# A change to a kernel

A Trainium2 kernel in raw Bass. Each change is traced through the code before it is run; then its result is given, and at the end why.

## The inputs

The reference program's inputs, by name, type and shape:

~~~text
x: float32 [8, 64, 256]
ctx_1024: float32 [8, 256, 256]
mask_Bx1xSxS2_ff1: float32 [8, 1, 64, 256]
L0_xattn_qkv_w: float32 [768, 256]
L0_xattn_qkv_b: float32 [768]
L0_xattn_sa_out_w: float32 [256, 256]
L0_xattn_sa_out_b: float32 [256]
L0_xattn_in_proj_w: float32 [768, 256]
L0_xattn_in_proj_b: float32 [768]
L0_xattn_mha_out_w: float32 [256, 256]
L0_xattn_mha_out_b: float32 [256]
L0_xattn_lin1_w: float32 [1024, 256]
L0_xattn_lin1_b: float32 [1024]
L0_xattn_lin2_w: float32 [256, 1024]
L0_xattn_lin2_b: float32 [256]
L0_xattn_ln1_g: float32 [256]
L0_xattn_ln1_b: float32 [256]
L0_xattn_ln2_g: float32 [256]
L0_xattn_ln2_b: float32 [256]
L0_xattn_ln3_g: float32 [256]
L0_xattn_ln3_b: float32 [256]
L0_attn_Wq: float32 [256, 256]
L0_attn_Wk: float32 [256, 256]
L0_attn_Wv: float32 [256, 512]
L0_attn_Wg: float32 [256, 512]
L0_attn_Wo: float32 [512, 256]
L0_attn_gn_weight: float32 [128]
L0_ffn_W1: float32 [256, 1024]
L0_ffn_b1: float32 [1024]
L0_ffn_W2: float32 [1024, 256]
L0_ffn_b2: float32 [256]
L0_ffn_ln_gamma: float32 [256]
L0_ffn_ln_beta: float32 [256]
L0_ffn_Wr: float32 [256, 8]
L0_ffn_br: float32 [8]
L1_xattn_Wq: float32 [16, 256, 16]
L1_xattn_bq: float32 [16, 16]
L1_xattn_Wk: float32 [16, 256, 16]
L1_xattn_bk: float32 [16, 16]
L1_xattn_Wv: float32 [16, 256, 16]
L1_xattn_bv: float32 [16, 16]
L1_xattn_Wo: float32 [256, 256]
L1_xattn_bo: float32 [256]
L1_attn_Wq: float32 [1024, 256]
L1_attn_Wk: float32 [1024, 256]
L1_attn_Wv: float32 [1024, 256]
L1_attn_Wo: float32 [256, 1024]
L1_attn_rel_emb: float32 [32, 16]
L1_ffn_gate_w: float32 [12, 256]
L1_ffn_expert_bias: float32 [12]
L1_ffn_w1: float32 [8, 512, 256]
L1_ffn_w2: float32 [8, 256, 512]
~~~

## The kernel

This version passes the check below. Parts that the changes do not touch are left out, as marked.

~~~python
from contextlib import ExitStack
import numpy as np
import concourse.bass as bass
from concourse import mybir
F32 = mybir.dt.float32
F32R = mybir.dt.float32r
BF16 = mybir.dt.bfloat16
U16 = mybir.dt.uint16
I32 = mybir.dt.int32
U32 = mybir.dt.uint32
ALU = mybir.AluOpType
ACT = mybir.ActivationFunctionType
AX = mybir.AxisListType
P = 128
NB, SQ, SK, D = 8, 64, 256, 256
T = NB * SQ
NT = T // P
NH = 2
# ... lines 19 to 21 left out
NSTEP1, NSTEP2 = 15, 16
# ... lines 23 to 38 left out
def job_order():
# ... lines 40 to 106 left out
    for h in H:
        for f in range(4):
            out.append(("c1", 0, h, f))
# ... lines 110 to 114 left out
    out.extend([("c2", 0, h) for h in H])
    out.extend([("c1", 1, h, f) for h in H for f in range(4)])
    out.extend([("c2", 1, h) for h in H])
# ... lines 118 to 152 left out
def _build(nc, A, out, ctx):
    def sb(name, shape, dt=F32):
        return ctx.enter_context(nc.sbuf_tensor(name, shape, dt))
    sems = {}
    def S(name):
        if name not in sems:
            sems[name] = ctx.enter_context(nc.semaphore(name))
        return sems[name]
    JOBS = {name: (i % 8, i // 8) for i, name in enumerate(job_order())}
    psum = ctx.enter_context(nc.psum_tensor("psum", [P, 8, 512], F32))
    full = [S(f"bank{b}_full") for b in range(8)]
    free = [S(f"bank{b}_free") for b in range(8)]
    def region(stack, suffix, dt):
        def one(name, *shape):
            return stack.enter_context(nc.sbuf_tensor(name + suffix, [P, *shape], dt))
        return (one("FV", 2, T),
# ... lines 169 to 171 left out
                one("RC", 8192),
                one("CTX", 2, NB * SK))
    with ExitStack() as earlier:
        FV, FK, BIG, RB, RC, CTX = region(earlier, "", F32)
    FVr, FKr, BIGr, RBr, RCr, CTXr = region(ctx, "_r", F32R)
    X = sb("X", [P, NT, D])
    Z = sb("Z", [P, NT, D])
    Y = sb("Y", [P, NT, D])
# ... lines 180 to 182 left out
    VB = sb("VB", [P, 2, 2, D])
    QD = sb("QD", [P, 2, 2, 8, SQ])
    PR = sb("PR", [P, 4, 512])
    PT = sb("PT", [P, 4, 512])
# ... lines 187 to 207 left out
    eps = sb("eps", [P, 1])
    sm = sb("sm", [P, 256])
    cnt = sb("cnt", [P, 8])
    cur = sb("cur", [P, 8])
    cand = sb("cand", [P, 8])
    kleft = sb("kleft", [P, 8])
# ... lines 214 to 220 stand in the diff
    signs = sb("signs", [P, 1])
    bound = sb("bound", [P, 8])
    lgt = sb("lgt", [P, 4, 12])
    m8 = sb("m8", [P, 4, 8])
    i8 = sb("i8", [P, 4, 8], U32)
# ... lines 226 to 228 left out
    bp_row = sb("bp_row", [P, D])
    bp_col = sb("bp_col", [P, 8])
    def part(region, at, *shape):
        n = int(np.prod(shape))
        v = region[:, at:at + n]
        if len(shape) == 2:
            v = v.rearrange("p (a b) -> p a b", a=shape[0])
        if len(shape) == 3:
            v = v.rearrange("p (a b c) -> p a b c", a=shape[0], b=shape[1])
# ... lines 238 to 244 left out
    c_w1 = [part(RC, 0, 2, 1024), part(RC, 4096, 2, 1024)]
    c_w2 = [part(RC, 2048, 8, 256), part(RC, 6144, 8, 256)]
    d_wq, d_wk, d_wv, d_wo = (part(RA, 512 * i, 2, 256) for i in range(4))
    d_mask = part(RB, 0, NB, SK)
    e_raw = [RC[:, 2048 * i:2048 * i + 2048] for i in range(4)]
# ... lines 250 to 263 left out
    f_act = [part(RC, 4096 + 2048 * i, 4, T) for i in range(2)]
    a_hid = part(BIG, 0, 8, T)
    b_v, b_g = part(BIG, 0, NT, 512), part(BIG, 2048, NT, 512)
    b_sq = QD[:].rearrange("p a c h n -> p (a c h n)").rearrange("p (t n) -> p t n", t=NT)
    b_o, b_ot = part(RA, 2048, NT, 512), part(RA, 4608, 4, T)
    c_hid = [part(BIG, 0, 8, T), part(BIG, 4096, 8, T)]
    e_q = [part(BIG, 0, 8, HT), part(CTX[:].rearrange("p k n -> p (k n)"), 2048, 8, HT)]
    e_k = [part(BIG, 2048, 8, HT), part(RA, 0, 8, HT)]
    e_v = part(BIG, 4096, 2, 1024)
    f_hid = [[part(BIGr, 4096 * i + 2048 * j, 4, T) for j in range(2)] for i in range(2)]
    inv_diag = {"a": FK[:].rearrange("p k n -> p (k n)").rearrange("p (a j n) -> p a j n", a=2, j=4),
# ... lines 275 to 280 stand in the diff
    def col(name, i):
        return cols[:, COL_AT[name] + i:COL_AT[name] + i + 1]
    def bank(name):
        return psum[:, JOBS[name][0], :]
    def over(ap, n):
        return ap.unsqueeze(1).to_broadcast([ap.shape[0], n, ap.shape[1]])
    def each(ap, n):
        return ap.unsqueeze(2).to_broadcast([ap.shape[0], ap.shape[1], n])
# ... lines 289 to 296 left out
    def taken(name):
        return free[JOBS[name][0]]
    def finished(eng, name):
        b, u = JOBS[name]
        eng.wait_ge(full[b], u + 1)
        return psum[:, b, :]
    def written(eng, name):
        b, u = JOBS[name]
        eng.wait_ge(free[b], u + 1)
# ... lines 306 to 308 left out
    def _(sp):
        def load(dst, name, src=None):
            sp.dma_start(dst, A[name] if src is None else src).then_inc(S("ld_" + name), 16)
# ... lines 312 to 322 left out
        load(c_w2[0], "ffn_w2")
# ... lines 324 to 352 left out
        finished(sp, ("c2", 1, 1))
# ... lines 354 to 365 left out
    def _(pe):
# ... lines 367 to 370 left out
        def to_fm(name, h, src, nk=2):
            ps = claim(pe, (name, h)).rearrange("p (c n) -> p c n", c=2)
            for t in (2 * h, 2 * h + 1):
                for c in range(2):
                    ins = pe.transpose(ps[:, c, (t % 2) * P:(t % 2 + 1) * P], src[:, t, c * P:(c + 1) * P],
                                       ident[:])
            ins.then_inc(filled((name, h)), 1)
        def fm(name, w, c0, src, tok):
            ps = claim(pe, name).rearrange("p (c n) -> p c n", c=2)
            for c in range(2):
                for k in range(2):
                    ins = pe.matmul(ps[:, c, :], w[:, k, (c0 + c) * P:(c0 + c + 1) * P], src[:, k, tok],
                                    start=(k == 0), stop=(k == 1))
            ins.then_inc(filled(name), 1)
        def tm(name, src, h, w, nk, n=256, t0=None):
            ps = claim(pe, name).rearrange("p (c n) -> p c n", c=2)
            for j in range(2):
                at = ((2 * h + j) if t0 is None else j) * P
                for k in range(nk):
                    ins = pe.matmul(ps[:, j, :n], src[:, k, at:at + P], w[:, k, :n],
                                    start=(k == 0), stop=(k == nk - 1))
            ins.then_inc(filled(name), 1)
        PASSES = ((0, 0), (0, 1), (1, 0))
        def split_matmul(dst, lhs, rhs, first=True, last=True):
# ... lines 395 to 397 left out
        def search():
            s, summing = divmod(parts[0], 2)
            parts[0] += 1
            if not summing:
                ps = claim(pe, ("cnt", s))
                for q in range(1, 4):
                    pe.wait_ge(S("smask_ready"), 3 * s + q)
# ... lines 405 to 408 left out
            else:
                ps = claim(pe, ("tot", s))
                written(pe, ("cnt", s))
                pe.matmul(ps[:, 0:8], onesf[:], cnt[:], start=True, stop=True).then_inc(filled(("tot", s)), 1)
# ... lines 413 to 421 left out
        def attention(p, wk, wv, n_s, steps):
# ... lines 423 to 437 left out
            def p_transpose(b, s):
# ... lines 439 to 445 left out
                ins.then_inc(filled((p + "PT", b, s)), 1)
# ... lines 447 to 478 left out
        def ffn_out(one, two, e, h, n_f, hid, w2):
            for f in range(n_f):
                written(pe, (one, e, h, f))
            tm((two, e, h), hid, h, w2, 2 * n_f)
# ... lines 483 to 509 left out
        for h in range(NH):
            written(pe, ("aO", 4 * h + 3))
            tm(("amo", h), FT, h, a_mo, 2)
# ... lines 513 to 524 left out
        for h in range(NH):
            ffn_out("af1", "af2", 0, h, 4, a_hid, a_l2)
# ... lines 527 to 545 left out
        for t in range(NT + 1):
            if t < NT:
# ... lines 548 to 551 left out
                for bp, c in ((0, 0), (0, 1), (1, 0), (1, 1)):
                    tok = slice(t * P + bp * 64, t * P + bp * 64 + 64)
                    for hp in range(2):
                        ps = bank(("bS", t, hp)).rearrange("p (c n) -> p c n", n=SQ)
# ... lines 556 to 559 left out
            if t > 0:
# ... lines 561 to 565 left out
                for hd in range(4):
                    for bp in range(2):
                        at = slice(bp * 64, bp * 64 + 64)
                        ps = bank(("bO", t - 1, bp))
                        ins = pe.matmul(ps[at, hd * P:(hd + 1) * P], PR[at, t - 1, hd * SQ:(hd + 1) * SQ],
# ... lines 571 to 583 left out
        for h in range(NH):
            for t in (2 * h, 2 * h + 1):
                written(pe, ("bOT", t))
            tm(("bwo", h), b_ot, h, b_wo, 4)
# ... lines 588 to 593 left out
        for h in range(NH):
            written(pe, ("cT", h))
            for f in range(4):
                ffn_in(("c1", 0, h, f), c_w1[0], h)
                search()
            if h == 0:
                for g in range(NH):
                    pe.wait_ge(S("c_y"), g + 1)
                    to_fm("cT2", g, Y)
                search()
                for g in range(NH):
                    written(pe, ("cT2", g))
                    tm(("cr", g), FV, g, Wr, 2, 8)
# ... lines 607 to 619 stand in the diff
        loaded("xq_w", "xk_w", "xv_w")
        for h in range(NH):
            written(pe, ("dT", h))
            fm(("dq", h), d_wq, 0, FT, half[h])
        attention("d", d_wk, d_wv, 4, 0)
        loaded("xo_w")
        for h in range(NH):
            written(pe, ("dO", 4 * h + 3))
            tm(("dmo", h), FT, h, d_wo, 2)
# ... lines 629 to 642 left out
        def scores(h):
# ... lines 644 to 646 left out
            for t in (2 * h, 2 * h + 1):
                for bp in range(2):
# ... lines 649 to 651 left out
                    for pr in range(8):
                        for hp in range(2):
                            at = slice(hp * 64, hp * 64 + 64)
                            ps = bank(("eS", t, bp, hp)).rearrange("p (c n) -> p c n", n=SQ)
# ... lines 656 to 668 left out
        def outputs(h):
            for t in (2 * h, 2 * h + 1):
                pe.wait_ge(S("e_p"), t + 1)
                for s in range(2):
                    ps = claim(pe, ("ePT", t, s))
                    for i in range(4):
                        pr = 4 * s + i
                        src = PR[:, 2 * (t % 2):2 * (t % 2) + 2, :].rearrange("p a n -> p (a n)")
                        ins = pe.transpose(ps[:, i * P:(i + 1) * P], src[:, pr * P:(pr + 1) * P], ident[:])
# ... lines 678 to 683 left out
                for hd in range(16):
                    pr, hp = hd // 2, hd % 2
                    for bp in range(2):
                        at = slice(bp * 64, bp * 64 + 64)
                        probs = PT[at, 2 * (t % 2) + pr // 4, (pr % 4) * P + hp * 64:(pr % 4) * P + hp * 64 + 64]
                        ins = pe.matmul(bank(("eO", t, bp))[hp * 64:hp * 64 + 64, pr * SQ:(pr + 1) * SQ],
# ... lines 690 to 717 left out
        for h in range(NH):
            written(pe, ("fT", h))
            tm(("fg", h), FT, h, gw, 2, 12)
# ... lines 721 to 743 left out
    def _(act):
# ... lines 745 to 747 left out
        def link(ins):
            chain[0] += 1
            ins.then_inc(S("act_chain"), 1)
            act.wait_ge(S("act_chain"), chain[0])
        def norm(h):
# ... lines 753 to 755 left out
            link(act.activation(lnv[:, t], mv[:, t, 1], ACT.Ln, bias=eps[:]))
            act.activation(rstd[:, t], lnv[:, t], ACT.Exp, scale=-0.5).then_inc(S("rstd_ready"), 1)
        def copy_fm(name, dst, bias=None, scale=1.0, func=ACT.Identity):
            ps = finished(act, name).rearrange("p (c n) -> p c n", c=2)
            if bias is None:
                act.activation(dst, ps, ACT.Copy, scale=scale).then_inc(taken(name), 1)
                return
            for c in range(2):
                ins = act.activation(dst[:, c, :], ps[:, c, :], func, bias=bias[c])
            ins.then_inc(taken(name), 1)
        def search():
            s = steps_done[0]
            steps_done[0] += 1
            act.wait_ge(S("cand_ready"), s + 1)
            act.activation(smask[:, 0, :], KEY[:, 0, :], ACT.Sign, bias=nbias[:], accum_out=signs[:])\
# ... lines 771 to 782 left out
        def attention(p, n_s, kb):
            if p == "d":
                keys_values(p, kb, n_s, 0)
            for b in range(NB):
                for s in range(n_s):
# ... lines 788 to 798 left out
                    else:
                        ps = PR[:, r, :]
                    for pr in range(2):
                        j = 2 * s + pr
                        ins = act.activation(PR[:, r, pr * 256:(pr + 1) * 256], ps[:, pr * 256:(pr + 1) * 256],
                                             ACT.Exp, bias=nmx[:, b % 2, j:j + 1],
                                             accum_out=sums[:, b % 2, j:j + 1])
                    ins.then_inc(taken(("aS", b, s)) if p == "a" else S("d_p"), 1)
# ... lines 807 to 843 left out
        for _ in range(5):
            search()
        for t in range(NT):
            act.activation(b_v[:, t, :], finished(act, ("bv", t)), ACT.Copy).then_inc(taken(("bv", t)), 1)
            act.activation(b_g[:, t, :], finished(act, ("bg", t)), ACT.Silu).then_inc(taken(("bg", t)), 1)
# ... lines 849 to 854 stand in the diff
            act.wait_ge(S("b_ms"), t + 1)
            link(act.activation(ms[:, t, :], ms[:, t, :], ACT.Ln, bias=eps[:], scale=1.0 / 128))
            act.activation(ms[:, t, :], ms[:, t, :], ACT.Exp, scale=-0.5).then_inc(S("b_rms"), 1)
        for t in range(NT):
            for bp in range(2):
                at = slice(bp * 64, bp * 64 + 64)
                ps = finished(act, ("bO", t, bp))
                act.activation(b_sq[at, t, :], ps[at, :], ACT.Square)
                act.activation(b_o[at, t, :], ps[at, :], ACT.Copy).then_inc(taken(("bO", t, bp)), 1)
            if t > 0:
                root(t - 1)
        root(NT - 1)
# ... lines 867 to 872 stand in the diff
        for h in range(NH):
            copy_fm(("cT", h), FT[:, :, half[h]])
        norm(0)
        norm(1)
        BIASES = [lambda f: bias2("ffn_b1", 2 * f),
                  lambda f: [bp_col[:, 2 * f:2 * f + 1], bp_col[:, 2 * f + 1:2 * f + 2]]]
        def gelu(e, h, f):
            copy_fm(("c1", e, h, f), c_hid[e][:, 2 * f:2 * f + 2, half[h]], BIASES[e](f), func=ACT.Gelu_apprx_tanh)
        for h in range(NH):
# ... lines 882 to 884 left out
                    search()
            if h == 0:
                for g in range(NH):
                    copy_fm(("cT2", g), FV[:, :, half[g]])
# ... lines 889 to 895 stand in the diff
        act.preload_act_table_set(TABLE)
        norm(0)
        norm(1)
        for h in range(NH):
# ... lines 900 to 910 left out
        def probs_values(h):
            for t in (2 * h, 2 * h + 1):
                act.wait_ge(S("e_shifted"), t + 1)
                p2 = PR[:, 2 * (t % 2):2 * (t % 2) + 2, :]
                act.activation(p2, p2, ACT.Exp).then_inc(S("e_exp"), 1)
                for n in range(2):
                    ps = finished(act, ("ev", t, n))
                    act.activation(e_v[:, t % 2, n * 512:(n + 1) * 512], ps, ACT.Copy)\
                       .then_inc(taken(("ev", t, n)), 1)
# ... lines 920 to 936 left out
        for h in range(NH):
            ps = finished(act, ("fT", h)).rearrange("p (c n) -> p c n", c=2)
            act.activation(FT[:, :, half[h]], ps, ACT.Copy)
            act.activation(x_split[0][:, :, half[h]], ps, ACT.Copy).then_inc(taken(("fT", h)), 1)
        act.wait_ge(S("f_gap"), 1)
        act.activation(sm[:, 0:4], sm[:, 0:4], ACT.Exp).then_inc(S("f_exp"), 1)
        for e in range(NE):
            for f in range(4):
# ... lines 945 to 948 left out
                act.activation(f_act[e % 2][:, f, :], ps, ACT.Silu).then_inc(taken(("f1", e, f)), 1)
                written(act, ("f1", e, f))
                act.activation(f_hid[e % 2][0][:, f, :], f_act[e % 2][:, f, :], ACT.Copy)\
                   .then_inc(S("f_high"), 1)
    @block.vector
    def _(dve):
# ... lines 955 to 962 stand in the diff
            dve.wait_ge(S("dve_chain"), chain[0])
        def statistics(h, src):
            for t in (2 * h, 2 * h + 1):
                ins = dve.bn_stats(st[:, t, :], src[:, t, :])
# ... lines 967 to 971 left out
        def normalise(h, src, dst, n, signal, gain=None, shift=None):
            dve.wait_ge(S("rstd_ready"), n)
            for t in (2 * h, 2 * h + 1):
                if gain is None:
                    ins = dve.tensor_scalar(dst[:, t, :], src[:, t, :], mv[:, t, 0:1], rstd[:, t:t + 1],
                                            ALU.subtract, ALU.mult)
                else:
                    link(dve.scalar_tensor_tensor(out=Y[:, t, :], in0=src[:, t, :], scalar=mv[:, t, 0:1],
                                                  in1=row(gain), op0=ALU.subtract, op1=ALU.mult))
                    ins = dve.scalar_tensor_tensor(out=dst[:, t, :], in0=Y[:, t, :], scalar=rstd[:, t:t + 1],
                                                   in1=row(shift), op0=ALU.mult, op1=ALU.add)
            if signal is None:
                link(ins)
            else:
                ins.then_inc(S(signal), 1)
        def norm_half(h, signal, src=X, dst=Z, gain=None, shift=None):
            statistics(h, src)
            normalise(h, src, dst, norms[0], signal, gain, shift)
        def plain_norm(signal, src=X, dst=Z, gain=None, shift=None):
            for h in range(NH):
                norm_half(h, signal, src, dst, gain, shift)
        def add_norm(name, h, signal, gain, shift):
# ... lines 994 to 996 left out
            dve.tensor_tensor(y, ps, y, ALU.add).then_inc(taken(job), 1)
            written(dve, job)
            norm_half(h, signal, Y, Z, gain, shift)
        def add_bias(bias, signal):
            dve.wait_ge(S(signal), 2)
            link(dve.tensor_tensor(Y[:], Z[:], over(row(bias), 4), ALU.add))
        def split_weights(e):
            dve.wait_ge(S(f"ld_f{e % 2}"), 16 * (e // 2 + 1))
# ... lines 1005 to 1011 stand in the diff
        def key(q, phase):
            if q >= 4:
                return bkey[:, q - 4, 0:srcs[q].shape[1]]
            return KEY[:, q if phase else q % 2, :]
        def keys_high():
            for n in ("ffn_w1", "ffn_w2", "kwant"):
                dve.wait_ge(S("ld_" + n), 16)
            dve.wait_ge(S("ld_cols"), 16)
            link(dve.memset(bkey[:], 65535))
# ... lines 1021 to 1043 stand in the diff
            if s == 0:
                keys_high()
# ... lines 1046 to 1058 stand in the diff
            parts[0] += 1
            if not summing:
                dve.wait_ge(S("signs_ready"), s + 1)
                dve.tensor_scalar(cnt[:, 0:1], signs[:], -0.5, LIN * D / P / 2, ALU.mult, ALU.add)
# ... lines 1063 to 1103 stand in the diff
                ps = finished(dve, (p + "PT", b, s))
                if n >= 4:
                    finished(dve, (p + "O", (n - 4) // n_s))
                dve.tensor_copy(PT[:, n % 4, :], ps).then_inc(taken((p + "PT", b, s)), 1)
            def invert(b, s):
# ... lines 1109 to 1116 left out
            for i in range(NB + 1):
                for s in range(n_s):
                    if i < NB:
# ... lines 1120 to 1126 left out
                        else:
                            if n >= 4:
                                finished(dve, ("dPT", *divmod(n - 4, n_s)))
                            for pr in range(2):
                                j = 2 * s + pr
                                ins = dve.tensor_tensor_reduce(
                                    PR[:, n % 4, pr * 256:(pr + 1) * 256], ps[:, pr, :], d_mask[:, i, :],
                                    rany[:, i:i + 1], -3.0e38, ALU.add, ALU.max, rmx[:, i % 2, j:j + 1])
                            ins.then_inc(taken(("dS", i, s)), 1)
                            written(dve, ("dS", i, s))
                            dve.tensor_scalar(nmx[:, i % 2, 2 * s:2 * s + 2], rmx[:, i % 2, 2 * s:2 * s + 2], -1.0,
                                              None, ALU.mult).then_inc(S("d_max"), 1)
# ... lines 1139 to 1148 left out
                if i > 0:
# ... lines 1150 to 1152 left out
                    for c in range(2):
                        ins = dve.tensor_scalar(FT[:, c, tok], ps[:, c, 0, :], hmask[:, even:even + 1], col(vb, c),
                                                ALU.mult, ALU.add)
                    link(ins)
                    ins = dve.scalar_tensor_tensor(out=FT[:, :, tok], in0=ps[:, 0:2, 1, :],
                                                   scalar=hmask[:, even + 1:even + 2], in1=FT[:, :, tok],
                                                   op0=ALU.mult, op1=ALU.add)
                    ins.then_inc(taken((p + "O", b)), 1)
# ... lines 1161 to 1169 left out
        def low_stream(h):
            dve.wait_ge(S("e_x_high"), h + 1)
            ps = finished(dve, ("eT", h)).rearrange("p (c n) -> p c n", c=2)
            dve.tensor_tensor(x_split[1][:, :, half[h]], ps, x_split[0][:, :, half[h]], ALU.subtract)\
               .then_inc(taken(("eT", h)), 1)
        dve.memset(eps[:], EPS).then_inc(S("eps_ready"), 1)
# ... lines 1176 to 1189 left out
        for h in range(NH):
            ps = finished(dve, ("aq", h)).rearrange("p (c n) -> p c n", c=2)
            for c in range(2):
                ins = dve.tensor_scalar(FV[:, c, half[h]], ps[:, c, :], col("q_b", c), 32.0 ** -0.5, ALU.add, ALU.mult)
            ins.then_inc(taken(("aq", h)), 1)
# ... lines 1195 to 1205 left out
        for h in range(NH):
            add_norm(("af2", 0), h, None, "ln3_g", "ln3_b")
            ins = dve.tensor_tensor(X[:, tiles[h], :], X[:, tiles[h], :], Z[:, tiles[h], :], ALU.add)
# ... lines 1209 to 1215 left out
        for h in range(NH):
            for a, b, dst, turned in (("bq", "bqs", FV, Y), ("bk", "bks", FK, Z)):
                ps = finished(dve, (a, h)).rearrange("p (c m s) -> p c m s", c=2, s=SQ)
                for c in range(2):
                    ins = dve.tensor_tensor(dst[:, c, half[h]].rearrange("p (m s) -> p m s", s=SQ), ps[:, c],
                                            over(rot[:, 0, :], 4), ALU.mult)
                ins.then_inc(taken((a, h)), 1)
# ... lines 1223 to 1225 left out
                dve.tensor_tensor(y, ps, over(rot[:, 1, :], 8), ALU.mult).then_inc(taken((b, h)), 1)
# ... lines 1227 to 1229 left out
        for t in range(NT):
            for hp in range(2):
                ps = finished(dve, ("bS", t, hp)).rearrange("p (c n) -> p c n", n=SQ)
                dst = PR[:, t, 0:256].rearrange("p (c g n) -> p c g n", c=2, g=2)[:, :, hp, :]
                dec = decay[:].rearrange("p (c g) n -> p c g n", g=2)[:, :, hp, :]
                dve.tensor_tensor(dst, ps[:, 0:2, :], dec, ALU.mult).then_inc(taken(("bS", t, hp)), 1)
            search()
        def squares(t):
            for bp in range(2):
                written(dve, ("bO", t, bp))
            dve.tensor_reduce(ms[:, t, :], b_sq[:, t, :].rearrange("p (a n) -> p a n", a=4), AX.X, ALU.add)\
               .then_inc(S("b_ms"), 1)
        squares(0)
        for t in range(NT):
# ... lines 1244 to 1247 left out
            link(dve.tensor_tensor(o4, o4, each(ms[:, t, :], 128), ALU.mult))
            dve.wait_ge(S("b_gain"), t + 1)
            dve.tensor_tensor(b_o[:, t, :], b_o[:, t, :], b_g[:, t, :], ALU.mult).then_inc(S("b_gated"), 1)
        search()
        for h in range(NH):
            ps = finished(dve, ("bwo", h)).rearrange("p (c n) -> p c n", c=2)
            dve.tensor_tensor(X[:, tiles[h], :], X[:, tiles[h], :], ps, ALU.add).then_inc(taken(("bwo", h)), 1)
# ... lines 1255 to 1261 left out
        for h in range(NH):
            ps = finished(dve, ("cr", h)).rearrange("p (c n) -> p c n", c=2)
            dve.tensor_tensor(lgt[:, tiles[h], 0:8], ps[:, :, 0:8], over(row("br"), 2), ALU.add)\
               .then_inc(taken(("cr", h)), 1)
            written(dve, ("cr", h))
# ... lines 1267 to 1274 stand in the diff
        link(dve.reciprocal(sm[:, 20:24], sm[:, 20:24]))
# ... lines 1276 to 1290 stand in the diff
                    ins = dve.scalar_tensor_tensor(out=X[:, t, :], in0=ps[:, t % 2, :],
                                                   scalar=weight[:, t:t + 1],
                                                   in1=X[:, t, :], op0=ALU.mult, op1=ALU.add)
                ins.then_inc(taken(("c2", e, h)), 1)
# ... lines 1295 to 1303 stand in the diff
        link(dve.tensor_scalar(d_mask, d_mask, 0.0, NEG, ALU.is_equal, ALU.mult))
        link(dve.tensor_reduce(rany[:], d_mask, AX.X, ALU.max))
        link(dve.tensor_scalar(rany[:], rany[:], 0.0, None, ALU.is_ge))
        for h in range(NH):
            ps = finished(dve, ("dq", h)).rearrange("p (c n) -> p c n", c=2)
            for c in range(2):
                ins = dve.tensor_scalar(FV[:, c, half[h]], ps[:, c, :], col("xq_b", c), 0.25, ALU.add, ALU.mult)
            ins.then_inc(taken(("dq", h)), 1)
        attention("d", 4, 14, "xv_b")
        for h in range(NH):
            ps = finished(dve, ("dmo", h)).rearrange("p (c n) -> p c n", c=2)
            xs = X[:, tiles[h], :]
            dve.tensor_tensor(xs, xs, ps, ALU.add).then_inc(taken(("dmo", h)), 1)
# ... lines 1317 to 1322 left out
        link(dve.tensor_tensor(e_bias, e_bias, over(e_causal, 8), ALU.add))
        def shift(h):
            for t in (2 * h, 2 * h + 1):
                p2 = PR[:, 2 * (t % 2):2 * (t % 2) + 2, :].rearrange("p a n -> p (a n)")
                if t >= 2:
                    finished(dve, ("ePT", t - 2, 1))
                for bp in range(2):
                    for hp in range(2):
                        at = slice(hp * 64, hp * 64 + 64)
                        ps = finished(dve, ("eS", t, bp, hp)).rearrange("p (c n) -> p c n", n=SQ)
                        dst = p2.rearrange("p (c g n) -> p c g n", c=8, g=2)[at, :, bp, :]
                        dve.tensor_tensor(dst, ps[at], e_bias[at], ALU.add).then_inc(taken(("eS", t, bp, hp)), 1)
                        written(dve, ("eS", t, bp, hp))
                pv = p2.rearrange("p (c n) -> p c n", n=SQ)
                mx = sm[:, 64 + 16 * (t % 2):80 + 16 * (t % 2)]
                link(dve.tensor_reduce(mx, pv, AX.X, ALU.max))
                dve.tensor_tensor(pv, pv, each(mx, SQ), ALU.subtract).then_inc(S("e_shifted"), 1)
        def normalised(h):
            for t in (2 * h, 2 * h + 1):
                p2 = PR[:, 2 * (t % 2):2 * (t % 2) + 2, :].rearrange("p a n -> p (a n)")
                pv = p2.rearrange("p (c n) -> p c n", n=SQ)
                mx = sm[:, 64 + 16 * (t % 2):80 + 16 * (t % 2)]
                dve.wait_ge(S("e_exp"), t + 1)
                link(dve.tensor_reduce(mx, pv, AX.X, ALU.add))
                link(dve.reciprocal(mx, mx))
                dve.tensor_tensor(pv, pv, each(mx, SQ), ALU.mult).then_inc(S("e_p"), 1)
        def transposed(h):
            for t in (2 * h, 2 * h + 1):
                for s in range(2):
# ... lines 1352 to 1354 left out
                    dve.tensor_copy(PT[:, 2 * (t % 2) + s, :], ps).then_inc(taken(("ePT", t, s)), 1)
        def low_outputs(h):
            for t in (2 * h, 2 * h + 1):
                for bp in range(2):
# ... lines 1359 to 1361 left out
                    dve.tensor_tensor(e_out[1][:, :, at], ps, e_out[0][:, :, at], ALU.subtract)\
                       .then_inc(taken(("eO", t, bp)), 1)
        def add_outputs(h):
            ps = finished(dve, ("ewo", h)).rearrange("p (c n) -> p c n", c=2)
            dve.tensor_tensor(X[:, tiles[h], :], X[:, tiles[h], :], ps, ALU.add).then_inc(taken(("ewo", h)), 1)
# ... lines 1367 to 1387 left out
        for h in range(NH):
            written(dve, ("fT", h))
            dve.tensor_tensor(x_split[1][:, :, half[h]], FT[:, :, half[h]], x_split[0][:, :, half[h]], ALU.subtract)\
               .then_inc(S("f_x_low"), 1)
        for h in range(NH):
            ps = finished(dve, ("fg", h)).rearrange("p (c n) -> p c n", c=2)
            dve.tensor_tensor(lgt[:, tiles[h], :], ps[:, :, 0:12], over(row("eb"), 2), ALU.add)\
               .then_inc(taken(("fg", h)), 1)
# ... lines 1396 to 1399 left out
        dve.tensor_tensor(sm[:, 0:4], m8[:, :, 1], m8[:, :, 0], ALU.subtract).then_inc(S("f_gap"), 1)
        link(dve.tensor_copy(i8f[:, :, 0:2], i8[:, :, 0:2]))
        dve.wait_ge(S("f_exp"), 1)
        link(dve.tensor_scalar(sm[:, 4:8], sm[:, 0:4], 1.0, None, ALU.add))
        link(dve.reciprocal(sm[:, 8:12], sm[:, 4:8]))
        link(dve.tensor_tensor(sm[:, 12:16], sm[:, 0:4], sm[:, 8:12], ALU.mult))
        for t in range(NT):
            dve.tensor_scalar(wgt[:, t, :], iota12[:], i8f[:, t, 0:1], sm[:, 8 + t:9 + t], ALU.is_equal, ALU.mult)
            link(dve.tensor_scalar(lgt[:, t, :], iota12[:], i8f[:, t, 1:2], sm[:, 12 + t:13 + t], ALU.is_equal,
                                   ALU.mult))
        link(dve.tensor_tensor(wgt[:], wgt[:], lgt[:], ALU.add))
        link(dve.tensor_reduce(sm[:, 16:20], wgt[:, :, 8:12], AX.X, ALU.add))
# ... lines 1412 to 1415 left out
        for e in range(NE + 1):
            if e < NE:
                if e >= 2:
                    finished(dve, ("f2", e - 2, 1))
                for f in range(4):
                    dve.wait_ge(S("f_high"), 4 * e + f + 1)
                    dve.tensor_tensor(f_hid[e % 2][1][:, f, :], f_act[e % 2][:, f, :],
                                      f_hid[e % 2][0][:, f, :], ALU.subtract).then_inc(S("f_low"), 1)
            if e > 0:
                for h in range(NH):
# ... lines 1426 to 1431 left out
                    ins.then_inc(taken(name), 1)
# ... lines 1433 to 1436 left out
    def _(pool):
# ... lines 1438 to 1464 left out
        def low_part(i):
            pool.wait_ge(S("e_w_high"), i + 1)
            pool.tensor_tensor(e_low[i], e_raw[i], e_high[i], ALU.subtract).then_inc(S("e_w_low"), 1)
        for q, name in ((0, "ffn_w1"), (1, "ffn_w2")):
            pool.wait_ge(S("ld_" + name), 16)
            src = RC[:, 2048 * q:2048 * q + 2048].bitcast(U16)[:, 0::2]
            pool.tensor_copy(low_half[:, q, :], src).then_inc(S("low_halves"), 1)
# ... lines 1472 to 1481 left out
        for t in range(NT):
            written(pool, ("bg", t))
            g4 = b_g[:, t, :].rearrange("p (a n) -> p a n", a=4)
            pool.tensor_tensor(g4, g4, over(row("gn"), 4), ALU.mult).then_inc(S("b_gain"), 1)
# ... lines 1486 to 1503 left out
    I = {k: np.asarray(v) for k, v in inputs.items()}
# ... lines 1505 to 1561 left out
    for size in (LIN * D, LIN * D, LIN, D):
# ... lines 1563 to 1577 left out
~~~

## The check

Each version is built for the chip and then run in the instruction-level simulator with its race detector on. The run must end, and the outputs must be finite and agree with the reference within bounds. A version can fail by a data race, a semaphore race, a deadlock, NaN or inf, wrong values, a read of memory that it has not written, or a refusal by the build. The simulator fills memory that was never written with NaN and refuses most reads of bytes that still belong to an earlier tile.

## Change 1, to the kernel above

~~~diff
--- before.py
+++ after.py
@@ -214,7 +214,9 @@
     base = sb("base", [P, 8])
     totals = sb("totals", [P, 8])
     fewer = sb("fewer", [P, 8])
-    thr = sb("thr", [P, 2, 8])
+    thr = sb("thr", [P, 1, 8])
+    nnext = sb("nnext", [P, 1])
+    warm = sb("warm", [P, 1])
     bkey = sb("bkey", [P, 4, 8], U16)
     below = sb("below", [P, 4, 8])
     nbias = sb("nbias", [P, 1])
@@ -275,6 +277,8 @@
                 "d": BIG[:, 0:2048].rearrange("p (a j n) -> p a j n", a=2, j=8)}
     KEY = BIG[:, 4096:8192].bitcast(U16).rearrange("p (q n) -> p q n", q=4)
     low_half = KEY[:, 2:4, :]
+    w1f, w2f = RC[:, 0:2048], RC[:, 2048:4096]
+    w_size = [PT[:].rearrange("p a n -> p (a n)"), PR[:].rearrange("p a n -> p (a n)")]
     smask = RC[:, 4096:8192].bitcast(BF16).rearrange("p (q n) -> p q n", q=4)
     def row(name, n=None):
         return rows[:, ROW_AT[name]:ROW_AT[name] + (n or ROW_N[name])]
@@ -607,13 +611,17 @@
                 search()
         for h in range(NH):
             ffn_out("c1", "c2", 0, h, 4, c_hid[0], c_w2[0])
-        pe.wait_ge(S("perturbed"), 1)
         for h in range(NH):
             for f in range(4):
+                if h == 0:
+                    pe.wait_ge(S("w1_perturbed"), f + 1)
                 ffn_in(("c1", 1, h, f), c_w1[1], h)
-        pe.wait_ge(S("perturbed"), 4)
-        for h in range(NH):
-            ffn_out("c1", "c2", 1, h, 4, c_hid[1], c_w2[1])
+        for h in range(NH):
+            for f in range(4):
+                written(pe, ("c1", 1, h, f))
+            if h == 0:
+                pe.wait_ge(S("w2_perturbed"), 4)
+            tm(("c2", 1, h), c_hid[1], h, c_w2[1], 8)
         for h in range(NH):
             pe.wait_ge(S("d_z"), h + 1)
             to_fm("dT", h, Z)
@@ -849,6 +857,7 @@
             if t % 2 == 1:
                 search()
         act.preload_act_table_set(TABLE)
+        act.activation(w_size[0], w1f, ACT.Abs).then_inc(S("w_sizes"), 1)
         search()
         search()
         def root(t):
@@ -867,6 +876,7 @@
         for t in range(NT):
             ps = finished(act, ("bOT", t)).rearrange("p (c n) -> p c n", c=4)
             act.activation(b_ot[:, :, t * P:(t + 1) * P], ps, ACT.Copy).then_inc(taken(("bOT", t)), 1)
+        act.activation(w_size[1], w2f, ACT.Abs).then_inc(S("w_sizes"), 1)
         search()
         norm(0)
         norm(1)
@@ -889,7 +899,8 @@
                 search()
         act.wait_ge(S("c_shifted"), 1)
         act.activation(lgt[:, :, 0:8], lgt[:, :, 0:8], ACT.Exp).then_inc(S("c_exp"), 1)
-        act.wait_ge(S("perturbed"), 2)
+        act.activation(warm[:], eps[:], ACT.Gelu_apprx_tanh)
+        act.wait_ge(S("b1_perturbed"), 1)
         for h in range(NH):
             for f in range(4):
                 gelu(1, h, f)
@@ -955,8 +966,7 @@
         chain = [0]
         norms = [0]
         parts = [0]
-        perturbed = [0]
-        scratch = [QD[:].rearrange("p a c h n -> p (a c h n)"), PT[:].rearrange("p a n -> p (a n)")]
+        scratch = QD[:].rearrange("p a c h n -> p (a c h n)")
         def link(ins):
             chain[0] += 1
             ins.then_inc(S("dve_chain"), 1)
@@ -1005,7 +1015,6 @@
             if e >= 3:
                 finished(dve, ("f2", e - 3, 1))
             dve.tensor_copy(f_split[e % 3][0], f_raw[e % 2]).then_inc(S("f_w_high"), 1)
-        w1f, w2f = RC[:, 0:2048], RC[:, 2048:4096]
         b1c = cols[:, COL_AT["ffn_b1"]:COL_AT["ffn_b1"] + 8]
         b2c = cols[:, COL_AT["ffn_b2"]:COL_AT["ffn_b2"] + 2]
         srcs = [w1f, w2f, w1f, w2f, b1c, b2c, b1c, b2c]
@@ -1021,23 +1030,50 @@
             for q in (0, 1, 4, 5, 6, 7):
                 ins = dve.tensor_scalar(key(q, 0), srcs[q].bitcast(U16)[:, 1::2], 0x7FFF, None, ALU.bitwise_and)
             link(ins)
-            dve.memset(cur[:], 0.0)
+            start_phase(0)
             dve.memset(base[:], 0.0)
             link(dve.tensor_copy(kleft[:], kwant[:]))
+        def start_phase(s):
+            dve.memset(cand[:], bit(s))
+            dve.memset(nbias[:], 0.5 - bit(s)).then_inc(S("cand_ready"), 1)
+            dve.memset(cur[:], 0.5 * bit(s))
+            link(dve.memset(nnext[:], 0.5 - 0.5 * bit(s)))
+        def next_bit(s):
+            tot = bank(("tot", s))[:, 0:8]
+            link(dve.tensor_tensor(fewer[:], tot, kleft[:], ALU.is_lt))
+            dve.scalar_tensor_tensor(out=cand[:], in0=fewer[:], scalar=bit(s), in1=cur[:], op0=ALU.mult, op1=ALU.add)
+            if bit(s) > 1.0:
+                dve.scalar_tensor_tensor(out=nbias[:], in0=fewer[:, 0:1], scalar=-bit(s), in1=nnext[:],
+                                         op0=ALU.mult, op1=ALU.add).then_inc(S("cand_ready"), 1)
+        def last_high(s):
+            tot = bank(("tot", s))[:, 0:8]
+            dve.tensor_tensor(totals[:], tot, fewer[:], ALU.mult).then_inc(taken(("tot", s)), 1)
+            written(dve, ("tot", s))
+            link(dve.tensor_tensor(base[:], base[:], totals[:], ALU.max))
+        def accept(s):
+            tot = bank(("tot", s))[:, 0:8]
+            ins = dve.tensor_tensor(totals[:], tot, fewer[:], ALU.mult)
+            ins.then_inc(taken(("tot", s)), 1)
+            dve.tensor_scalar(cur[:], cand[:], bit(s + 1) * (0.5 if bit(s + 1) > 1.0 else 1.0), None, ALU.subtract)
+            dve.tensor_scalar(nnext[:], nbias[:], 0.5 * bit(s + 1), None, ALU.add)
+            written(dve, ("tot", s))
+            dve.tensor_tensor(base[:], base[:], totals[:], ALU.max)
         def keys_low():
-            dve.tensor_copy(thr[:, 0, :], cur[:])
+            dve.tensor_copy(thr[:].bitcast(I32)[:, 0, :], cand[:])
             link(dve.tensor_tensor(kleft[:], kleft[:], base[:], ALU.subtract))
             dve.wait_ge(S("low_halves"), 2)
             other = RC[:, 5120:7168].bitcast(U16).rearrange("p (q n) -> p q n", q=2)
             for q in range(2):
-                dve.tensor_scalar(other[:, q, :], KEY[:, q, :], cur[:, q + 2:q + 3], 65535.0, ALU.not_equal, ALU.mult)
-                link(dve.tensor_scalar(KEY[:, q, :], KEY[:, q, :], cur[:, q:q + 1], 65535.0, ALU.not_equal, ALU.mult))
+                dve.tensor_scalar(other[:, q, :], KEY[:, q, :], cand[:, q + 2:q + 3], 65535.0, ALU.not_equal, ALU.mult)
+                link(dve.tensor_scalar(KEY[:, q, :], KEY[:, q, :], cand[:, q:q + 1], 65535.0, ALU.not_equal, ALU.mult))
                 link(dve.tensor_tensor(KEY[:, q, :], KEY[:, q, :], low_half[:, q, :], ALU.max))
                 link(dve.tensor_tensor(KEY[:, q + 2, :], low_half[:, q, :], other[:, q, :], ALU.max))
             for q in range(4, 8):
-                link(dve.tensor_scalar(key(q, 1), key(q, 0), cur[:, q:q + 1], 65535.0, ALU.not_equal, ALU.mult))
+                link(dve.tensor_scalar(key(q, 1), key(q, 0), cand[:, q:q + 1], 65535.0, ALU.not_equal, ALU.mult))
                 link(dve.tensor_tensor(key(q, 1), key(q, 1), srcs[q].bitcast(U16)[:, 0::2], ALU.max))
-            link(dve.memset(cur[:], 0.0))
+            start_phase(NSTEP1)
+            thr_bits = thr[:].bitcast(I32)[:, 0, :]
+            dve.tensor_scalar(thr_bits, thr_bits, 16, None, ALU.logical_shift_left)
         def bit(s):
             return float(1 << (NSTEP1 - 1 - s if s < NSTEP1 else N_SEARCH - 1 - s))
         def compare(s):
@@ -1046,13 +1082,14 @@
             if s == NSTEP1:
                 keys_low()
             phase = int(s >= NSTEP1)
-            dve.tensor_scalar(cand[:], cur[:], bit(s), None, ALU.add)
-            dve.tensor_scalar(nbias[:], cur[:, 0:1], -1.0, 0.5 - bit(s), ALU.mult, ALU.add).then_inc(S("cand_ready"), 1)
             dve.wait_ge(S("cand_ready"), s + 1)
+            dve.tensor_tensor(below[:], bkey[:], each(cand[:, 4:8], 8), ALU.is_lt)
             for q in range(1, 4):
                 dve.tensor_scalar(smask[:, q, :], key(q, phase), cand[:, q:q + 1], None, ALU.is_lt)\
                    .then_inc(S("smask_ready"), 1)
-            link(dve.tensor_tensor(below[:], bkey[:], each(cand[:, 4:8], 8), ALU.is_lt))
+            if s not in (0, NSTEP1):
+                accept(s - 1)
+            dve.wait_ge(S("smask_ready"), 3 * s + 1)
             dve.tensor_reduce(cnt[:, 4:8], below[:], AX.X, ALU.add)
         def search():
             s, summing = divmod(parts[0], 2)
@@ -1063,41 +1100,44 @@
                 ps = finished(dve, ("cnt", s))
                 dve.tensor_copy(cnt[:, 1:4], ps[:, 1:4]).then_inc(taken(("cnt", s)), 1)
                 return
-            ps = finished(dve, ("tot", s))
-            dve.tensor_tensor(fewer[:], ps[:, 0:8], kleft[:], ALU.is_lt)
-            dve.tensor_copy(totals[:], ps[:, 0:8]).then_inc(taken(("tot", s)), 1)
-            written(dve, ("tot", s))
-            link(dve.scalar_tensor_tensor(out=cur[:], in0=fewer[:], scalar=bit(s), in1=cur[:],
-                                          op0=ALU.mult, op1=ALU.add))
-            if s < NSTEP1:
-                link(dve.tensor_tensor(totals[:], totals[:], base[:], ALU.subtract))
-                link(dve.tensor_tensor(totals[:], totals[:], fewer[:], ALU.mult))
-                link(dve.tensor_tensor(base[:], base[:], totals[:], ALU.add))
+            finished(dve, ("tot", s))
+            next_bit(s)
+            if s == NSTEP1 - 1:
+                last_high(s)
             if s + 1 < N_SEARCH:
                 compare(s + 1)
+            else:
+                dve.tensor_copy(totals[:], bank(("tot", s))[:, 0:8]).then_inc(taken(("tot", s)), 1)
         def bounds():
-            link(dve.tensor_copy(thr[:, 1, :], cur[:]))
-            hi, lo = bound[:].bitcast(I32), sm[:, 208:216].bitcast(I32)
-            dve.tensor_copy(hi, thr[:, 0, :])
-            link(dve.tensor_copy(lo, thr[:, 1, :]))
-            link(dve.tensor_scalar(hi, hi, 16, None, ALU.logical_shift_left))
-            link(dve.tensor_tensor(hi, hi, lo, ALU.bitwise_or))
-            for a in (0, 4):
-                low, apart = bound[:, a + 2:a + 4], sm[:, 216:218]
-                link(dve.tensor_tensor(apart, bound[:, a:a + 2], low, ALU.is_gt))
-                link(dve.tensor_tensor(low, low, apart, ALU.mult))
-                link(dve.scalar_tensor_tensor(out=low, in0=apart, scalar=-1.0, in1=low, op0=ALU.add, op1=ALU.add))
-        def perturb(src, dst, q):
-            n = src.shape[1]
-            t1, t2 = scratch[0][:, 0:n], scratch[1][:, 0:n]
-            link(dve.tensor_scalar(t1.bitcast(I32), src.bitcast(I32), 0x7FFFFFFF, None, ALU.bitwise_and))
-            link(dve.tensor_scalar(t2, t1, bound[:, q:q + 1], None, ALU.is_ge))
-            link(dve.scalar_tensor_tensor(out=t2, in0=t1, scalar=bound[:, q + 2:q + 3], in1=t2,
+            bits, lo = bound[:].bitcast(I32), sm[:, 208:216].bitcast(I32)
+            link(dve.tensor_copy(lo, cand[:]))
+            link(dve.tensor_tensor(bits, thr[:].bitcast(I32)[:, 0, :], lo, ALU.bitwise_or))
+            ends = bound[:].rearrange("p (a b) -> p a b", a=2)
+            low, apart = ends[:, :, 2:4], sm[:, 216:220].rearrange("p (a b) -> p a b", a=2)
+            link(dve.tensor_tensor(apart, ends[:, :, 0:2], low, ALU.is_gt))
+            link(dve.tensor_tensor(low, low, apart, ALU.mult))
+            link(dve.scalar_tensor_tensor(out=low, in0=apart, scalar=-1.0, in1=low, op0=ALU.add, op1=ALU.add))
+        def perturb(src, size, dst, spare, q, signal=None):
+            link(dve.tensor_scalar(spare, size, bound[:, q:q + 1], 1.25, ALU.is_ge, ALU.subtract))
+            link(dve.scalar_tensor_tensor(out=spare, in0=size, scalar=bound[:, q + 2:q + 3], in1=spare,
                                           op0=ALU.is_le, op1=ALU.subtract))
-            link(dve.scalar_tensor_tensor(out=t2, in0=t2, scalar=0.8, in1=src, op0=ALU.mult, op1=ALU.mult))
-            dve.tensor_tensor(dst, src, t2, ALU.add).then_inc(S("perturbed"), 1)
-            perturbed[0] += 1
-            dve.wait_ge(S("perturbed"), perturbed[0])
+            ins = dve.scalar_tensor_tensor(out=dst, in0=spare, scalar=0.8, in1=src, op0=ALU.mult, op1=ALU.mult)
+            if signal is None:
+                link(ins)
+            else:
+                ins.then_inc(S(signal), 1)
+        def sizes(src, dst):
+            dve.tensor_scalar(dst.bitcast(I32), src.bitcast(I32), 0x7FFFFFFF, None, ALU.bitwise_and)
+        def perturb_first():
+            for f in range(4):
+                src, size, dst, spare = (w.rearrange("p (k n) -> p k n", k=2)[:, :, f * D:(f + 1) * D]
+                                         for w in (w1f, w_size[0], RC[:, 4096:6144], scratch))
+                perturb(src, size, dst, spare, 0, "w1_perturbed")
+        def perturb_second():
+            for f in range(4):
+                src, size, dst, spare = (w[:, 512 * f:512 * f + 512]
+                                         for w in (w2f, w_size[1], RC[:, 6144:8192], scratch))
+                perturb(src, size, dst, spare, 1, "w2_perturbed")
         def attention(p, n_s, even, vb):
             def transposed(b, s):
                 n = n_s * b + s
@@ -1267,8 +1307,14 @@
         lg = lgt[:, :, 0:8]
         link(dve.tensor_reduce(sm[:, 16:20], lg, AX.X, ALU.max))
         dve.tensor_tensor(lg, lg, each(sm[:, 16:20], 8), ALU.subtract).then_inc(S("c_shifted"), 1)
+        sizes(b1c, sm[:, 232:240])
+        sizes(row("ffn_b2"), bp_row[:])
         for _ in range(5):
             search()
+        bounds()
+        perturb(b1c, sm[:, 232:240], bp_col[:], sm[:, 224:232], 4, "b1_perturbed")
+        dve.wait_ge(S("w_sizes"), 2)
+        perturb_first()
         dve.wait_ge(S("c_exp"), 1)
         dve.tensor_reduce(sm[:, 20:24], lg, AX.X, ALU.add)
         link(dve.tensor_reduce(sm[:, 24:28], lgt[:, :, 1:8], AX.X, ALU.add))
@@ -1276,15 +1322,12 @@
         w_clean, w_others = sm[:, 32:36], sm[:, 36:40]
         dve.tensor_tensor(w_clean, lgt[:, :, 0], sm[:, 20:24], ALU.mult)
         link(dve.tensor_tensor(w_others, sm[:, 24:28], sm[:, 20:24], ALU.mult))
-        bounds()
-        perturb(w1f, RC[:, 4096:6144], 0)
-        perturb(b1c, bp_col[:], 4)
-        perturb(row("ffn_b2"), bp_row[:], 5)
-        def add_expert(e, weight, b2):
+        def add_bias2(weight, b2):
             for t in range(NT):
                 ins = dve.scalar_tensor_tensor(out=X[:, t, :], in0=b2, scalar=weight[:, t:t + 1], in1=X[:, t, :],
                                                op0=ALU.mult, op1=ALU.add)
             link(ins)
+        def add_expert(e, weight):
             for h in range(NH):
                 ps = finished(dve, ("c2", e, h)).rearrange("p (c n) -> p c n", c=2)
                 for t in (2 * h, 2 * h + 1):
@@ -1295,9 +1338,12 @@
                 written(dve, ("c2", e, h))
                 if e:
                     norm_half(h, "d_z")
-        add_expert(0, w_clean, row("ffn_b2"))
-        perturb(w2f, RC[:, 6144:8192], 1)
-        add_expert(1, w_others, bp_row[:])
+        add_expert(0, w_clean)
+        perturb_second()
+        add_bias2(w_clean, row("ffn_b2"))
+        perturb(row("ffn_b2"), bp_row[:], bp_row[:], scratch[:, 0:D], 5)
+        add_bias2(w_others, bp_row[:])
+        add_expert(1, w_others)
         dve.wait_ge(S("d_z"), 2)
         link(dve.tensor_tensor(X[:], X[:], over(row("xo_b"), 4), ALU.add))
         dve.wait_ge(S("ld_mask"), 32)
~~~

### Trace

1. Hunks in order.
 - Allocations: `thr` becomes [P,1,8]; `nnext` and `warm` are new; `w1f`/`w2f` move up; `w_size` names PT and PR.
 - PE: `perturbed` is replaced by `w1_perturbed` (per f) and `w2_perturbed` (4).
 - ACT: two Abs passes RC→PT and RC→PR (`w_sizes`), a warm Gelu, a wait on `b1_perturbed`.
 - DVE: one scratch (QD); search rewritten with `start_phase`, `next_bit`, `last_high`, `accept`; `keys_low` reads `cand`; `compare` reordered; `bounds` and `perturb` rewritten; `sizes`, `perturb_first` and `perturb_second` added; expert biases moved.

2. Allocation. `thr` shrinks by 32 bytes per partition and two [P,1] tensors are added, so growth is small. `warm` is written once and read by none. `nnext` is first written by `memset` in `start_phase`. Closed.

3. Who fills `w_size[0]`? ACT runs Abs over `w1f` into PT. Is w1 loaded? ACT has already passed `cand_ready` waits in earlier `search()` calls, and DVE raises `cand_ready` only after `keys_high` waits for `ld_ffn_w1` and `ld_ffn_w2`. PT's last readers are PE matmuls of attention a, which precede the `bv` jobs ACT has already waited for; the Trainium skill on TensorE says matmuls complete in program order. Closed.

4. `w_size[1]` is PR, written after the ACT loop over `finished(act, ("bOT", t))`. The `bO` matmuls read PR, and their copies feed the transposes, so PR is idle. DVE waits `w_sizes` ≥ 2 before `perturb_first`. ACT issues both Abs passes before `c_exp`, so no cycle forms. Closed.

5. Search arithmetic. Let c be the accepted value; the old candidate was c + bit.
 - s=0: cand=16384, cur=8192, nbias=0.5−16384, nnext=0.5−8192. `next_bit(0)` gives cand = fewer·16384+8192: 24576 or 8192, correct. nbias is 0.5−24576 or 0.5−8192, correct.
 - Middle, s=7: `accept(6)` sets cur = cand − 0.5·bit(7), which is c + bit(8). Correct.
 - s=14, bit 1: `accept(13)` sets cur = cand − 1 = c, so `next_bit(14)` leaves the final high value in cand. `keys_low` reads cand, as needed.
 - s=15: bit 32768; s=30: bit 1, final low value in cand.
 - base as a max is right, since accepted counts grow with the candidate.

6. Counts of `cand_ready`: `start_phase(0)` gives 1, `next_bit(0..13)` brings 15, and `compare(14)` waits 15. `next_bit(14)` gives none; `start_phase(15)` makes 16 and `compare(15)` waits 16. `next_bit(15..29)` reaches 31, matching `compare(30)`. Closed.

7. Ordering inside the search on DVE.
 - `below` is reduced after `dve.wait_ge(S("smask_ready"), 3 * s + 1)`. For s=0 that is 1, raised by the q=1 comparison issued after `below`; on the strict FIFO queue its completion covers `below`. Closed.
 - `cur` and `nnext` from `accept` are unlinked. Their next reader comes after `finished(dve, ("tot", s))`; PE raises that only after `written(pe, ("cnt", s))`, whose increment is on a later DVE copy. Closed.
 - In `next_bit`, cand is unlinked. For s=0..13 and 15..29 the following nbias write raises `cand_ready`, and `compare(s+1)` waits it. For s=14 `last_high` raises the tot bank's free semaphore after cand and `written(dve, ("tot", s))` waits it, before `keys_low` reads cand. Closed.
 - For s=30, `bit(s) > 1.0` is false, so nbias is skipped. `last_high` is not called, since 30 is not 14. The else branch issues only `dve.tensor_copy(totals[:], bank(("tot", s))[:, 0:8]).then_inc(taken(("tot", s)), 1)`. No wait follows in `search()`.

8. What reads cand next? After `for _ in range(5): search()` stands `bounds()`. Its first data instruction is `link(dve.tensor_copy(lo, cand[:]))`; a link waits after the instruction it wraps, not before. Does an earlier wait cover the cand write? The last one before it is the link on `fewer`, which precedes cand's write. Thus the write of cand and the read of cand are two DVE instructions with only the totals copy between them and no wait. The Trainium skill on VectorE states that the DRAIN does not make a same-engine read-after-write safe and that AWS's compiler treats one as needing a semaphore; it also says one intervening DVE op removed the stale read as measured. That makes silicon likely benign, but supplies no semaphore ordering for the detector.

9. Is the last of the five calls really the summing half of s=30? The old `bounds` copied the final `cur` with no later search before it, and the old final step wrote `cur` under a `link`. So the final half lies within those calls. Were it an earlier call, the count would run past N_SEARCH. The old `link` on `cur` is the wait that the rewrite dropped for the last step.

10. `perturb`: (size≥b) − 1.25, then (size≤b2) − that, then ·0.8·src gives src·(1 + 0.8(le − ge)), the old formula. The slices of w1 are [2,256] columns f·256, matching `ffn_in` at f; w2 slices of 512 complete at count 4. `spare` pieces of QD are disjoint over f. Closed.

11. `bounds`: `ends[:, :, 0:2]` covers elements 0,1,4,5 and `low` covers 2,3,6,7. `apart` is four wide at sm 216:220, clear of 224:240. `thr` is shifted once, long before its reader. Closed.

12. Expert tail: `add_bias2` follows `written(dve, ("c2", e, h))`, so X is settled, and it ends in a link. PE's c2(1) needs `w2_perturbed`, which DVE raises after `add_expert(0)`; that depends only on c2(0). No cycle. SP's `finished(sp, ("c2", 1, 1))` precedes the later section printed as left out. ACT's gelu(1) writes c_hid[1] over KEY after `b1_perturbed`, behind all searches. Closed.

13. Weighing: arithmetic, counts and cross-engine orders hold. One read, of `cand` in `bounds` after s=30, has no wait behind its writer, on every schedule. The forecast is a race report on that SBUF tensor; the remaining doubt is whether the detector accepts the intervening DVE instruction as order.

Verdict before the run: it fails with a data race (chance of passing: 14 in 100).

### Result

The version failed with a data race.

~~~text
RaceCondition: Single-core race (core 0)
READ(cand) without proper synchronization with prior op WRITE(cand) which is DVE instruction #692, but this READ is only synchronized with DVE instructions through #691.
Prior Instruction I-6840 : DVE TensorScalarPtr wait:S[dve_chain]>=102 out=[dt.float32@cand_set:[[8, 128], [1, 8]]] in=[dt.float32@fewer_set:[[8, 128], [1, 8]], 1, dt.float32@cur_set:[[8, 128], [1, 8]]] op0=AluOpType.mult reverse0=False op1=AluOpType.add reverse1=False apply_transpose=False is_tensor_scalar_addr=False is_scalar_tensor_tensor=True is_tensor_tensor_scan=False negate_second_output=False 
Current Instruction I-6842 : DVE TensorCopy out=[dt.int32@sm_set+208:[[256, 128], [1, 8]]] in=[dt.float32@cand_set:[[8, 128], [1, 8]]]  update:S[dve_chain]++1
~~~

## Trying a fix

Step 8 found it: WRITE(cand), DVE #692, is the scalar_tensor_tensor in `next_bit(30)`; the READ is `link(dve.tensor_copy(lo, cand[:]))`, synchronized only through #691, the linked `fewer`. A repair must supply a wait behind #692; the totals copy already carries an increment, so waiting there suffices.

~~~diff
--- before.py
+++ after.py
@@ -1109,4 +1109,5 @@
             else:
                 dve.tensor_copy(totals[:], bank(("tot", s))[:, 0:8]).then_inc(taken(("tot", s)), 1)
+                written(dve, ("tot", s))
         def bounds():
             bits, lo = bound[:].bitcast(I32), sm[:, 208:216].bitcast(I32)
~~~

The totals copy follows the `cand` write on the strict FIFO VectorE queue, so its completion covers that write, as in `last_high`. `written` adds a wait and no increment, so every count stays. The awaited increment belongs to an instruction already issued, so no deadlock arises. Steps 5 to 7 and 10 to 12 support the rest; the remaining risk is a second fault in the new expert tail or in a left-out user of PT, PR or QD. Chance of passing: 84 in 100.

The patched version passed the check.

The run confirms that a wait on the `totals` copy orders the last `cand` write before `bounds` for the checker; the patched version was not run on a chip. The patch cures the fault and keeps the whole change. It gives up only issuing the first copy in `bounds` before the `totals` copy completes. A `link` on the `cand` write at s=30 should do as well. The run showed no second fault in the expert tail.

## Why change 1 failed

The rule is that a same-engine read-after-write on VectorE needs a semaphore wait or an explicit drain between the two; the Trainium skill on VectorE says that the DRAIN after each op does not make it safe. Before the change, the `link(...)` around the write of `cur` protected the final value in every step. In the rewrite `cand_ready` takes over that work, and at s=30 `if bit(s) > 1.0` skips it, with no `last_high` or `compare` after it.

The skill measured stale reads between consecutive DVE operations, and found that one intervening operation removed them. Such an operation stands here, so harm on a chip is unclear (not run).

The trace in hindsight. The forecast of the change was right, and step 8 decided it. Step 9 rests on left-out search calls and infers that s=30 ends within the five; the fault's place at the copy in `bounds` agrees. Step 3's account of PT's last readers also rests partly on left-out lines. The result settles step 13's doubt: the checker did not take the intervening DVE instruction as order. The patched version keeps the candidate arithmetic, the `below` order, `accept`, `bounds` and `perturb` as the change wrote them, so no check failure came from them there.

To carry over. When the per-step wait on a loop's running value is folded into a conditional signal, follow the last step, where that signal is skipped, to the first reader after the loop and find the wait that covers the write. An unrelated instruction between the two is not that wait.
